# A change to a kernel

A Trainium2 kernel in raw Bass. Each change is traced through the code before it is run; then its result is given, and at the end why.

## The inputs

From the reference program:

~~~python
kernel_name = 'mk_sandwich_d2_jaxref_r8_f634f7'
~~~

The reference program's inputs, by name, type and shape:

~~~text
L0_attn_x: float32 [2, 512, 256]
L0_attn_rms_w: float32 [256]
L0_attn_wq: float32 [256, 256]
L0_attn_bq: float32 [256]
L0_attn_wk: float32 [256, 256]
L0_attn_bk: float32 [256]
L0_attn_wv: float32 [256, 256]
L0_attn_bv: float32 [256]
L0_attn_wo: float32 [256, 256]
L0_attn_bo: float32 [256]
L0_ffn_router_w: float32 [8, 256]
L0_ffn_down_w: float32 [8, 16, 256]
L0_ffn_up_w: float32 [8, 256, 16]
L1_attn_wq: float32 [256, 256]
L1_attn_wk: float32 [256, 256]
L1_attn_wv: float32 [256, 256]
L1_attn_wo: float32 [256, 256]
L1_attn_lq1: float32 [32]
L1_attn_lk1: float32 [32]
L1_attn_lq2: float32 [32]
L1_attn_lk2: float32 [32]
L1_ffn_router_w: float32 [256, 64]
L1_ffn_router_bias: float32 [64]
L1_ffn_wg: float32 [64, 256, 64]
L1_ffn_wu: float32 [64, 256, 64]
L1_ffn_wd: float32 [64, 64, 256]
L1_ffn_swg: float32 [2, 256, 256]
L1_ffn_swu: float32 [2, 256, 256]
L1_ffn_swd: float32 [2, 256, 256]
~~~

## The kernel

This version passes the check below. Parts that the changes do not touch are left out, as marked.

~~~python
from contextlib import ExitStack
import numpy as np
import concourse.bass as bass
from concourse import mybir
P = 128
B, S, D = 2, 512, 256
TOK = B * S
NT = TOK // P
TB = S // P
KT = D // P
HEADS0, HD0 = 16, 16
ROT = HD0 // 2
# ... lines 13 to 20 left out
LAMBDA_INIT = 0.2
NEG = -1.0e30
SLOT = (32, 64)
GROUPS = (4, 8)
CHUNKS = ((0,), (1, 3), (2,))
OFF = {0: 0, 1: 0, 3: S - P, 2: 0}
WIDTH = tuple(max(OFF[j] + S - P * j for j in tiles) for tiles in CHUNKS)
NCH = len(CHUNKS)
QSTEPS = 2 * NCH
QUADS = MAPS // 4
PSLOTS = 4
STEPS = QUADS * QSTEPS
WEIGH_AT = (5, 7, 8)
# ... lines 34 to 57 stand in the diff
TILE_AT = ((0, 1, 2, 3), (0, 6, 7, 8))
NORM_AT, MORE_AT, PARTS_AT, LOW_AT, TURNED_AT, STORE_AT = (1, 1), (1, 2), (2, 2), (2, 3), (2, 5), (3, 5)
OUT1, LN5, ADD5, NORM6, TURN3, ROUTE, ROUTED_EXP = 0, 3, 8, 14, 15, 16, 19
AFTER1 = ROUTED_EXP + 1
def apart(b, i):
    return b == 1 and i < 1
BESIDE01 = {step: (LN1, ADD1) if step == LN1 else (step,) for step in range(PREP) if step <= LAST_STEP and step != ADD1}
BETWEEN = ((1, 0), (0, ADD3), (1, 1), (1, 2), (0, NORM4), (1, 3), (0, TURN2), (1, 4), (0, PREP), (1, 5), (0, PREP + 1),
           (0, PREP + 2), (1, LN1), (0, PREP + 3), (0, PREP + 4), (1, ADD1), (0, PREP + 5), (0, PREP + 6))
PREP_AT = 18
BESIDE10 = {0: (NORM2,), 2: (TURN1,), 4: (INNER,), 5: (EXPS,), 7: (GATED,), 9: (UP,), 10: (LN3,), 12: (ADD3,), 14: (NORM4,), 16: (TURN2,)}
BESIDE10.update({PREP_AT + n: (PREP + n,) for n in range(TILE_AT[1][TB - 1] + STORE_AT[0] + 1)})
BESIDE11 = {step: (step,) for step in range(AFTER1)}
def plan():
    def beside(l, b, stage, b2, steps):
        for step in range(max(LAST_STEP, *steps) + 1):
            if step <= LAST_STEP:
                yield "attend", l, b, step
            for late in steps.get(step, ()):
                yield stage, 0, b2, late
    for step in range(max(LAST_STEP + 1, MAX_STEPS)):
        yield "attend", 0, 0, step
    yield from beside(0, 1, "after0", 0, BESIDE01)
    for b, step in BETWEEN:
# ... lines 82 to 84 left out
    for step in range(AFTER1):
# ... lines 86 to 96 left out
RING = 24
def lead(i):
    return U + i // 6
OWN = NT
MAGIC = 12582912.0
def opening():
    yield "qk", 0
    yield "v", 0
    yield "parts", 0
    yield "qk", 1
    yield "v", 1
    yield "qk", 2
    yield "turn", 0
# ... lines 110 to 119 stand in the diff
            for at, kind, n in between[i]:
                if at == pair:
                    yield kind, n
    yield "again", TB - 1
def build(nc, x, rms_w, wqkv0, bqkv0, wo0, bo0, wrd0, up0, wqkv1, wo1, lvec, router1, rbias1, wgu1, wd1,
          wsgu, wsd, rope, ident_in, mask_in, before_in, out, h_dram, y_dram):
    f32, f32r, bf16, f16 = mybir.dt.float32, mybir.dt.float32r, mybir.dt.bfloat16, mybir.dt.float16
    u32, i32 = mybir.dt.uint32, mybir.dt.int32
    ALU, ACT, AX = mybir.AluOpType, mybir.ActivationFunctionType, mybir.AxisListType
    ctx = ExitStack()
    with ctx:
        def sb(name, shape, dt=f32):
            return ctx.enter_context(nc.sbuf_tensor(name, shape, dt))
        def at(name, offset, shape, dt):
# ... lines 134 to 136 left out
        X = sb("X", [P, NT, D])
        H = sb("H", [P, NT, D])
        XN = sb("XN", [P, NT, D])
        XT = sb("XT", [P, B, KT, S])
        QK = sb("QK", [P, 2, 2 * D])
        RA = sb("RA", [P, 2 * D])
        RB = sb("RB", [P, 2 * D])
        QP0 = sb("QP0", [P, B, TB, 2 * D])
        KP0 = sb("KP0", [P, 2, 2 * D])
        QKP1 = QP0[:, :, :, :].rearrange("p b t c -> p b (t c)").rearrange(
            "p r (a c) -> p r a c", a=2)
        arena = sb("arena", [P, 3 * 8192])
        base = nc.lookup_mloc(arena).addr
# ... lines 150 to 156 stand in the diff
        WD = arena[:, E1 * KT * P:E1 * KT * P + E1 // 2 * D]
        VA = sb("VA", [P, NT, HEADS0, 32])
        V1 = VA[:, :, :, :].rearrange("p t h c -> p t (h c)")[:, :, 0:D]
        OT = sb("OT", [P, 4, S])
        ones32 = sb("ones32", [P, 32])
        ident = sb("ident", [P, P])
        rope_sb = sb("rope_sb", [P, TB, 4, ROT])
        wq_sb = sb("wq_sb", [P, KT, 3 * D])
        wo_sb = sb("wo_sb", [P, KT, D])
        bqkv_sb = sb("bqkv_sb", [P, 3 * D])
        bo_sb = sb("bo_sb", [P, D])
        rms_sb = sb("rms_sb", [P, KT])
        wrd_sb = sb("wrd_sb", [P, KT, E0 + E0 * I0])
# ... lines 170 to 195 left out
        NA, NB = KP0[:, 0, :], KP0[:, 1, :]
        RA0, RB0 = (RA[:, :], RA[:, :]), (RB[:, :], RB[:, :])
        q0 = QP0[:, :, :, :].rearrange("p b t c -> p (b t c)")
# ... lines 199 to 201 left out
        kf = KP0[:, :, :].rearrange("p r c -> p (r c)")
# ... lines 203 to 205 left out
        SG = RB[:, :].rearrange("p (r c) -> p r c", r=4)
        vf = VA[:, :, :, :].rearrange("p t h c -> p (t h c)")
# ... lines 208 to 222 left out
        WSD = QK[:, :, :].rearrange("p a c -> p (a c)").rearrange("p (n c) -> p n c", n=NSB)
# ... lines 224 to 230 left out
        before = sb("before", [P, P], bf16)
# ... lines 232 to 237 left out
        count2, slots2, upto, past, step2 = (bqkv_sb[:, PAIRS * a:PAIRS * (a + 1)] for a in range(5))
        slot0 = bqkv_sb[:, 5 * PAIRS:7 * PAIRS].rearrange("p (g a) -> p g a", a=2)
# ... lines 240 to 249 left out
        spare = bqkv_sb[:, 7 * PAIRS:7 * PAIRS + NTILE]
# ... lines 251 to 259 left out
        PSUM = ctx.enter_context(nc.psum_tensor("PSUM", [P, 8, 512], f32))
        def bank(n, k=1):
            return PSUM[:, n:n + k, :].rearrange("p a c -> p (a c)")
# ... lines 263 to 286 left out
        s_qkve = sem("s_qkve")
        s_ve0 = sem("s_ve0")
        s_ss = sem("s_ss")
        s_rs1 = sem("s_rs1")
        s_ro = sem("s_ro")
        s_hi = sem("s_hi")
        s_hi2 = sem("s_hi2")
        s_pad = sem("s_pad")
        s_tps = sem("s_tps")
        s_tev = sem("s_tev")
        s_mps = sem("s_mps")
        s_mrd = sem("s_mrd")
        s_neg = sem("s_neg")
        s_rqps = sem("s_rqps")
        s_rq = sem("s_rq")
# ... lines 302 to 379 left out
        def tunits(l):
            return [(a, 4 * n) for a in (0, 1) for n in range(GROUPS[l] // 4)]
        MUNITS = [(i, n) for i in range(TB) for n in range(HEADS0)]
        def max_ops(step):
            return [(k, kind, tile, head) for k, (at, kind, tile, head) in enumerate(BESIDE) if at == step]
        def max_bank(k):
            return bank(5 + k % MAX_BANKS)
# ... lines 387 to 390 left out
        def project_banks0(c):
            return (2, 3) if c == 1 else (4, 5)
        def prep_tile(b, step, at):
            for i in range(TB):
                if step == PREP + TILE_AT[b][i] + at[apart(b, i)]:
# ... lines 396 to 404 left out
        def high_parts(sc, did, settle, qp, kp, rq, rk, d):
            did(sc.activation(qp[:, :, 0:d].bitcast(f32r), rq, ACT.Copy))
            did(sc.activation(kp[:, :, 0:d].bitcast(f32r), rk, ACT.Copy))
            did(sc.activation(qp[:, :, d:2 * d].bitcast(f32r), rq, ACT.Copy))
            did(sc.activation(kp[:, :, 2 * d:3 * d].bitcast(f32r), rk, ACT.Copy), s_hi)
        def high_parts1(sc, did, qp, kp, rq, rk, d):
            did(sc.activation(qp[:, :, 0:d].bitcast(f32r), rq, ACT.Copy))
            did(sc.activation(kp[:, :, 0:d].bitcast(f32r), rk, ACT.Copy), s_hi)
# ... lines 413 to 415 left out
        def low_parts(pool, qp, kp, rq, rk, d):
            pool.tensor_tensor(qp[:, :, 2 * d:3 * d], rq, qp[:, :, 0:d], ALU.subtract)
            pool.tensor_tensor(kp[:, :, d:2 * d], rk, kp[:, :, 0:d], ALU.subtract).then_inc(s_pad, 1)
        def parts0(c):
            qp = QP0[:, c // TB, c % TB, :].rearrange("p (h c) -> p h c", c=32)
            kp = KP0[:, c % 2, :].rearrange("p (h c) -> p h c", c=32)
            ra = QK[:, 1, c % 2 * D:(c % 2 + 1) * D].rearrange("p (h f) -> p h f", f=ROT)
            return qp, kp, ra[:, 0:16, :], ra[:, 16:32, :], ROT
        def parts1(c):
            qp = QKP1[:, c % 2, 1, :].rearrange("p (h c) -> p h c", c=64)
            kp = QKP1[:, c % 2, 0, :].rearrange("p (h c) -> p h c", c=64)
            q16 = QK[:, c % 2, :].rearrange("p (m d) -> p m d", d=HH)
            return qp, kp, q16[:, 0:16, :], q16[:, 16:32, :], HH
        def at_step(step):
            q, r = divmod(step, QSTEPS)
            return q, r // 2, r % 2
        def weighs_at(step):
            for r, chunk in zip(WEIGH_AT, range(NCH)):
                q, rest = divmod(step - r, QSTEPS)
# ... lines 435 to 437 left out
        def quad_at(step, at):
            q, rest = divmod(step - at, QSTEPS)
            return q if not rest and 0 <= q < QUADS else None
        def weighed(at, q):
            return NCH * (QUADS * at + q + 1)
        @block.sync
        def _(sp):
            sp.dma_start(X[:, 0:TB, :], x[0:S, :].rearrange("(t p) d -> p t d", p=P)).then_inc(s_x0, 16)
            sp.dma_start(ident[:, :], ident_in).then_inc(s_id, 16)
# ... lines 447 to 449 left out
            sp.dma_start(bqkv_sb[:, :], bqkv0.partition_broadcast(P)).then_inc(s_wc, 16)
# ... lines 451 to 469 left out
            sp.wait_ge(s_tps, 2 * NT + 4 * NT)
# ... lines 471 to 498 left out
        def _(pool):
            pool.memset(unread[:, :], 0.0)
            pool.memset(PR[:, 1, 0, 0:D], 0.0).then_inc(s_zero, 1)
            pool.memset(VA[:, :, :, :], 0.0).then_inc(s_fill, 1)
            pool.memset(KP0[:, :, :], 0.0).then_inc(s_fill, 1)
            pool.memset(QP0[:, :, :, :], 0.0)
            pool.wait_ge(s_fill, 2)
            pool.memset(VA[:, :, :, HD0:HD0 + 1], 1.0)
            pool.memset(KP0[:, :, :].rearrange("p r (h c) -> p r h c", c=32)[:, :, :, 3 * ROT:3 * ROT + 2], 1.0).then_inc(s_pool, 1)
            pool.iota(iota_f[:, :], [[1, E1]], base=0, channel_multiplier=0,
                      allow_small_or_imprecise_dtypes=True)
            pool.iota(iotaf[:, :], [[1, P]], base=1, channel_multiplier=0,
                      allow_small_or_imprecise_dtypes=True)
            pool.iota(tokid[:, :], [[P, NT]], base=-TOK, channel_multiplier=1,
                      allow_small_or_imprecise_dtypes=True)
            pool.iota(spread[:, :], [[1, 1]], base=-TOK, channel_multiplier=TOK // P,
# ... lines 515 to 523 stand in the diff
                tiles = PR[:, (NCH * (QUADS * at + q) + chunk) % PSLOTS, 2 * half:2 * half + 2, :]
                pool.wait_ge(s_p, at * STEPS + step + 1)
                for j in CHUNKS[chunk]:
                    diag = tiles[:, :, OFF[j]:OFF[j] + P]
                    ins = pool.affine_select(diag, diag, [[0, 2], [1, P]], ALU.is_ge, 0.0, base=0, channel_multiplier=-1)
                ins.then_inc(s_mk, 1)
            def after0(b, step):
                if (b, step) == (0, ADD3):
                    pool.wait_ge(s_rqps, 2 * TB)
                    pool.memset(QP0[:, :, :, :], 0.0).then_inc(s_padz, 1)
                i = prep_tile(b, step, LOW_AT)
                if i is not None:
                    c = b * TB + i
# ... lines 537 to 542 stand in the diff
                if stage == "attend":
                    attend(l, b, step)
                elif stage == "after0":
                    after0(b, step)
            for b in range(B):
                pool.wait_ge(s_hd[b], 16)
            pool.wait_ge(s_idx, 1)
            for i in range(NTILE):
                if i == U:
                    pool.wait_ge(s_wk, 1)
                if i >= lead(i):
                    pool.wait_ge(s_tx, i - lead(i) + 1)
                pool.indirect_dma_start(out=XGR[i % RING], out_offset=None, in_=h_dram,
# ... lines 556 to 558 left out
            for j in range(NC):
# ... lines 560 to 567 left out
                elif c == 0:
# ... lines 569 to 578 left out
        def _(pe):
            def turn_tokens(k, b, first):
                pe.wait_ge(s_xn[b], k + 1)
                for kt in range(KT):
                    for i in range(TB):
                        mm = pe.transpose(bank(first + kt)[:, i * P:(i + 1) * P],
                                          XN[:, b * TB + i, kt * P:(kt + 1) * P], ident[:, :])
                mm.then_inc(s_xtps[b], 1)
            def project_qk(b, i, qk):
                for kt in range(KT):
                    pe.matmul(qk, XT[:, b, kt, i * P:(i + 1) * P], wq_sb[:, kt, 0:2 * D],
                              start=(kt == 0), stop=(kt == KT - 1))
            def project_v(b, i, v):
                for kt in range(KT):
                    mm = pe.matmul(v[:, 0:D], XT[:, b, kt, i * P:(i + 1) * P],
                                   wq_sb[:, kt, 2 * D:3 * D], start=(kt == 0), stop=(kt == KT - 1))
                mm.then_inc(s_qkv, 1)
            def turn_padded0(b, i, again):
                c = b * TB + i
                pe.wait_ge(s_pad, c + 1)
                for n, (q, g0) in enumerate(tunits(0)):
                    u = 2 * c + n
                    if u >= 2:
                        pe.wait_ge(s_tev, u - 1)
                    if again and n == 0:
                        pe.wait_ge(s_rq, again)
                    src = QP0[:, b, i, :] if q else KP0[:, c % 2, :]
                    for g in range(4):
                        mm = pe.transpose(turn_bank(c, n)[:, g * P:(g + 1) * P], src[:, g * P:(g + 1) * P], ident[:, :])
                    mm.then_inc(s_tps, 1)
            def maxima(b, i, n, o):
                g, row = slot(0, n)
# ... lines 611 to 616 stand in the diff
                    mm = pe.transpose(o[:, g * P:(g + 1) * P], QP0[:, b, i, g * P:(g + 1) * P], ident[:, :])
                mm.then_inc(s_rqps, 1)
            def weigh(l, b, q, chunk):
                at = 2 * l + b
                c = QUADS * at + q
                pe.wait_ge(s_mk, at * STEPS + QSTEPS * q + 2 * (chunk + 1))
                if c and chunk == 0:
                    pe.wait_ge(s_pve, c if l or c <= QUADS else c - 1)
                for j in CHUNKS[chunk]:
                    for ones in range(1 + l):
                        for k in range(4):
                            m = map_of(l, 4 * q + k)
                            if ones:
                                o, lhs = bank(5), ones32[:, :]
                            elif l:
                                o, lhs = bank(4), V1[:, b * TB + j, m // 2 * HD1:(m // 2 + 1) * HD1]
                            else:
                                o, lhs = weigh_bank(b, q), VA[:, b * TB + j, m, :]
                            mm = pe.matmul(o[32 * k:32 * k + 32, j * P:S], lhs,
                                           PR[:, (NCH * c + chunk) % PSLOTS, k, OFF[j]:OFF[j] + S - j * P],
                                           start=(j == 0), stop=(j == CHUNKS[-1][-1]), tile_position=(0, 32 * k))
                mm.then_inc(s_pv, 1)
            def scores(l, b, step):
                c = (2 * l + b) * STEPS + step
                if c >= 2:
                    pe.wait_ge(s_p, c - 1)
                q, chunk, half = at_step(step)
                for j in CHUNKS[chunk]:
                    for k in (2 * half, 2 * half + 1):
                        g, row = slot(l, map_of(l, 4 * q + k))
                        mm = pe.matmul(bank(k)[:, OFF[j]:OFF[j] + S - j * P], KTr[row:row + SLOT[l], b, g, j * P:(j + 1) * P],
                                       QT[row:row + SLOT[l], b, g, j * P:S], start=True, stop=True)
# ... lines 649 to 654 stand in the diff
                    pe.wait_ge(s_tevk, 2 * TB * (b + 1))
                    pe.wait_ge(s_ve, TB * (b + 1))
                if step < STEPS:
                    scores(l, b, step)
                if l == 0 and b == 0 and step < MAX_STEPS:
                    max_beside(step)
                if weighs_at(step):
                    weigh(l, b, *weighs_at(step))
# ... lines 663 to 676 stand in the diff
                    tiles, at, n = (2 * r, 2 * r + 1), OUT0 + 3 * r, b * TB // 2 + r
                    if step == at:
                        if r == 0:
                            pe.wait_ge(s_pve, 4 * (b + 1))
                        else:
                            pe.wait_ge(s_ont, n)
                            pe.wait_ge(s_woe, n)
                        for t in range(2):
                            for g in range(4):
                                mm = pe.transpose(bank(lo + t)[:, g * P:(g + 1) * P],
                                                  OT[:, g, tiles[t] * P:(tiles[t] + 1) * P], ident[:, :])
                        mm.then_inc(s_otps, 1)
                    if step == at + 1:
                        pe.wait_ge(s_on, n + 1)
                        for kt in range(KT):
                            for t in range(2):
                                mm = pe.transpose(bank(lo)[:, (2 * kt + t) * P:(2 * kt + t + 1) * P],
                                                  XN[:, b * TB + tiles[t], kt * P:(kt + 1) * P], ident[:, :])
                        mm.then_inc(s_ontps, 1)
                    if step == at + 2:
# ... lines 697 to 712 left out
                if step == GATED:
                    pe.wait_ge(s_aw, b + 1)
                    for i in range(TB):
                        mm = pe.transpose(bank(lo)[:, i * P:(i + 1) * P], RB0[b][:, i * P:(i + 1) * P], ident[:, :])
# ... lines 717 to 727 left out
                if i is not None:
# ... lines 729 to 732 left out
                    else:
                        pe.wait_ge(s_qkve1, c)
                        pe.wait_ge(s_ve, c)
                        if apart(b, i - 1):
                            pe.wait_ge(s_tevk, 2 * c)
                            pe.wait_ge(s_tev, 2 * NT + 2 * c)
                    project_qk(b, i, bank(6))
                    project_v(b, i, bank(7))
                i = prep_tile(b, step, TURNED_AT)
                if i is not None:
                    c = b * TB + i
                    pe.wait_ge(s_pad, NT + c + 1)
# ... lines 745 to 748 left out
                    elif i == b:
                        pe.wait_ge(s_p, (b + 2) * STEPS)
                    for half in range(2):
                        for q in range(2):
                            had = 2 * c + half if apart(b, i) and half else 2 * (c - 1) + half + 1
                            if apart(b, i) and not half or i == b and not apart(b, i):
                                had = 0
                            if had and q:
                                pe.wait_ge(s_tev, 2 * NT + had)
                            elif had:
                                pe.wait_ge(s_tevk, had)
                            for g in range(4):
                                mm = pe.transpose(bank(padded_bank(b, i, half, q))[:, g * P:(g + 1) * P],
                                                  QKP1[:, c % 2, q, (4 * half + g) * P:(4 * half + g + 1) * P], ident[:, :])
                            mm.then_inc(s_tps, 1)
            def shared_up(u, parts=(0, 1)):
                if u == 0:
                    pe.wait_ge(s_ws, 32)
                    pe.wait_ge(s_p, 4 * STEPS)
                if u in UP_AFTER and parts[0] == 0:
# ... lines 769 to 774 left out
                for part in parts:
# ... lines 776 to 779 left out
                if parts[-1]:
# ... lines 781 to 787 left out
            def after1(b, step):
                if b:
                    for u in SHARED_AT.get(step, ()):
# ... lines 791 to 816 left out
            turned, again = 0, 0
            for kind, n in opening():
                if kind == "qk":
                    if n < 2:
                        pe.wait_ge(s_xt[n], 1)
                    else:
                        pe.wait_ge(s_qkve, 1 if n == 2 else n)
                    project_qk(n // TB, n % TB, bank(project_banks0(n)[0]))
                if kind == "v":
                    if n >= 2:
                        pe.wait_ge(s_ve0, 1 if n == 2 else n)
                    project_v(n // TB, n % TB, bank(project_banks0(n)[1]))
                if kind == "turn":
                    turn_padded0(n // TB, n % TB, again)
                    turned = n
                if kind == "again":
                    pe.wait_ge(s_tev, 2 * turned + 1)
                    turn_again(0, n, bank(6), n)
                    again = n + 1
                if kind == "pair":
                    if n == 0:
                        pe.wait_ge(s_mask, 16)
                    if n == 1:
                        pe.wait_ge(s_qkve, 2)
                        pe.wait_ge(s_ve0, 2)
                    if n % (HEADS0 // 2) == 0:
                        pe.wait_ge(s_tev, 2 * (n // (HEADS0 // 2)) + 2)
                    if n >= 2:
# ... lines 845 to 853 stand in the diff
            pe.wait_ge(s_rq, TB)
            pe.wait_ge(s_mrd, len(MUNITS))
            for stage, l, b, step in plan():
                if stage == "attend":
                    attend(l, b, step)
                elif stage == "after0":
                    after0(b, step)
                else:
                    after1(b, step)
            shared_up(4, (0,))
            pe.wait_ge(s_oh, B)
            pe.wait_ge(s_gt, AT_ONCE)
# ... lines 866 to 876 left out
            for n in range(NC):
                if n == 8:
                    pe.wait_ge(s_hi0, 1)
                    pe.transpose(bank(7)[0:NC, 2 * P:3 * P], hi[:, :], ident[:, :]).then_inc(s_tmps, 1)
# ... lines 881 to 889 left out
            def columns(tab, top, i):
                _, v = nc.values_load_multi_w_load_instructions(
                    tab[0:1, i:i + 4], engines=[mybir.EngineType.PE], min_val=0, max_val=top,
                    skip_runtime_bounds_check_because="the pair is at most 31")
# ... lines 894 to 898 left out
            def step(i):
                if i < NTILE:
# ... lines 901 to 903 left out
                    for kt in range(KT):
                        mm = pe.transpose(bank(i % 2)[:, kt * P:(kt + 1) * P], XGR[i % RING][:, kt * P:(kt + 1) * P], ident[:, :])
# ... lines 906 to 938 left out
        def _(sc):
            last = [None, 0]
            counts = {}
            def did(ins, s=None):
                s = s or s_ac
                ins.then_inc(s, 1)
                counts[id(s)] = counts.get(id(s), 0) + 1
                last[:] = [s, counts[id(s)]]
            def settle():
                sc.wait_ge(last[0], last[1])
            def root(src, dst, bias, s):
                did(sc.activation(dst, src, ACT.Ln, bias=bias, scale=1.0))
# ... lines 951 to 962 left out
            def store_padded(b, i, turned, q, g0, o):
                sc.wait_ge(s_tps, turned)
                dst = (QT if q else KTr)[:, b, g0:g0 + 4, i * P:(i + 1) * P]
                did(sc.activation(dst, o.rearrange("p (g c) -> p g c", g=4), ACT.Copy), s_tev)
            def store_again(b, i, o, no):
                sc.wait_ge(s_rqps, b * TB + no + 1)
                did(sc.activation(QT[:, b, 0:4, i * P:(i + 1) * P], o.rearrange("p (g c) -> p g c", g=4), ACT.Copy), s_rq)
            def attend(l, b, step):
                at = 2 * l + b
                if step == 0 and at == 1:
                    sc.wait_ge(s_lamd, 1)
                    did(sc.activation(lam_sb[:, 2:4], lam_sb[:, 0:2], ACT.Exp), s_lame)
                if step < STEPS:
                    q, chunk, half = at_step(step)
                    n = NCH * (QUADS * at + q) + chunk
                    sc.wait_ge(s_sc, at * STEPS + step + 1)
# ... lines 979 to 982 left out
                                      scale=0.5 if l == 0 else 4.0), s_p)
                if quad_at(step, SUM_AT) is not None:
                    sums(l, b, quad_at(step, SUM_AT))
                if at == 0 and step < MAX_STEPS:
                    max_beside(step)
            def sums(l, b, q):
                if l:
                    n = b * 4 + q
                    sc.wait_ge(s_pv, weighed(2 + b, q))
                    if n:
                        sc.wait_ge(s_pve, 8 + n)
                    did(sc.activation(NA, bank(5), ACT.Ln))
# ... lines 995 to 1003 stand in the diff
                    if step == OUT0 + 3 * r + 1:
                        sc.wait_ge(s_ontps, b * TB // 2 + r + 1)
                        did(sc.activation(XT[:, b, :, 2 * r * P:2 * (r + 1) * P],
                                          bank(lo).rearrange("p (k c) -> p k c", k=KT), ACT.Copy), s_ont)
                for k, at in ((1, ADD1), (2, NORM2), (3, ADD3), (4, NORM4)):
                    if step == at:
                        rstd_of(k, b)
                if step == TURN1:
                    store_xt(1, b, lo)
                if step == EXPS:
                    sc.wait_ge(s_lmax, b + 1)
                    did(sc.activation(exl[:, :, b * E0:(b + 1) * E0], shl[:, :, b * E0:(b + 1) * E0], ACT.Exp))
# ... lines 1016 to 1026 left out
                if i is not None:
                    c = b * TB + i
                    sc.wait_ge(s_ro, NT + c + 1)
                    if c == 0:
                        sc.wait_ge(s_padz, 1)
                    if c >= 2:
                        sc.wait_ge(s_tps, 2 * NT + 4 * (c - 1))
# ... lines 1034 to 1040 left out
                if i is not None:
                    c = b * TB + i
                    sc.wait_ge(s_qkv, NT + c + 1)
                    if c >= 2:
                        sc.wait_ge(s_pad, NT + c - 1)
# ... lines 1046 to 1049 left out
                    did(sc.activation(QK[:, c % 2, :], bank(6), ACT.Copy), s_qkve1)
                i = prep_tile(b, step, STORE_AT)
                if i is not None:
                    c = b * TB + i
                    for half in range(2):
                        store_padded(b, i, 2 * NT + 4 * c + 2 * half + 2, 1, 4 * half, bank(padded_bank(b, i, half, 1)))
# ... lines 1056 to 1067 left out
            def after1(b, step):
# ... lines 1069 to 1073 left out
                for k, at in ((5, ADD5), (6, NORM6)):
                    if step == at:
# ... lines 1076 to 1093 left out
            for kind, n in opening():
                if kind == "parts":
                    sc.wait_ge(s_ro, n + 1)
                    if n >= 2:
                        sc.wait_ge(s_tps, 2 * (n - 1))
                    high_parts(sc, did, settle, *parts0(n))
                if kind == "turn":
                    for half in range(2):
                        store_padded(n // TB, n % TB, 2 * n + half + 1, *tunits(0)[half], turn_bank(n, half))
                if kind == "again":
                    store_again(0, n, bank(6), n)
            sc.wait_ge(s_zeroed, 16)
            for stage, l, b, step in plan():
                if stage == "attend":
                    attend(l, b, step)
                elif stage == "after0":
# ... lines 1110 to 1128 left out
            def fetch_up(t):
                if t < NTILE:
                    _, ups[t // 4] = nc.values_load_multi_w_load_instructions(
                        TABG[0:1, t:t + 4], engines=[mybir.EngineType.Activation], min_val=0, max_val=(PAIRS - 1) * KT * 2 * P,
                        skip_runtime_bounds_check_because="the pair is at most 31")
# ... lines 1134 to 1172 left out
        def _(dv):
            last = [None, 0]
            counts = {}
            def did(ins, s=None):
                s = s or s_dv
                ins.then_inc(s, 1)
                counts[id(s)] = counts.get(id(s), 0) + 1
                last[:] = [s, counts[id(s)]]
            def settle():
                dv.wait_ge(last[0], last[1])
            def stats(k, b, src):
                for i in range(TB):
                    did(dv.bn_stats(st[:, b * TB + i, :], src[:, b * TB + i, :]))
# ... lines 1186 to 1189 left out
            def normalise(k, b, src, dst, s=None):
                dv.wait_ge(s_rstd[b], k + 1)
                for i in range(TB):
                    t = b * TB + i
                    did(dv.tensor_scalar(dst[:, t, :], src[:, t, :], mv[:, t, 0:1], rstd[:, t:t + 1],
# ... lines 1195 to 1232 left out
            settle()
            for h in range(B):
                t = slice(h * TB, (h + 1) * TB)
                did(dv.tensor_tensor(H[:, t, :], H[:, t, :], bc(bo_sb[:, :], TB), ALU.add))
            dv.wait_ge(s_ld, 64)
            did(dv.tensor_tensor(lv_sb[:, 0:4:2, :], lv_sb[:, 0:4:2, :], lv_sb[:, 1:4:2, :], ALU.mult))
            settle()
            did(dv.tensor_reduce(lam_sb[:, 0:2], lv_sb[:, 0:4:2, :], AX.X, ALU.add), s_lamd)
            dv.wait_ge(s_pool, 2)
            did(dv.tensor_copy(iota16[:, :], iotaf[:, :]))
            did(dv.tensor_copy(place[0:F1, :], iotaf[0:F1, :]))
            did(dv.tensor_scalar(place[F1:2 * F1, :], iotaf[F1:2 * F1, :], -1.0, None, ALU.mult))
# ... lines 1245 to 1255 stand in the diff
                pairs = QK[:, 0, :].rearrange("p (h f t) -> p h f t", f=ROT, t=2)
                ra = QK[:, 1, c % 2 * D:(c % 2 + 1) * D].rearrange("p (h f) -> p h f", f=ROT)
                rb = RT[:, :].rearrange("p (h f) -> p h f", f=ROT)
                did(dv.tensor_tensor(ra, pairs[:, :, :, 0], bc(rope_sb[:, i, 0, :], 32), ALU.mult))
# ... lines 1260 to 1266 stand in the diff
                dv.wait_ge(s_mps, b * len(MUNITS) + m + 1)
                if b or m >= 2:
                    dv.wait_ge(s_mrd, b * len(MUNITS) + m - 1)
                did(dv.tensor_tensor_reduce(MSK[m % 2][:, 0:nk], o[:, 0:nk], MASKQ[:, S - nk:S], op0=ALU.add, op1=ALU.max,
                                            scale=1.0, scalar=NEG, accum_out=mx[:, c, n:n + 1]), s_mrd)
                if last_head:
                    qp = QP0[:, b, i, :].rearrange("p (n c) -> p n c", c=32)
                    settle()
                    did(dv.tensor_scalar(qp[:, :, 3 * ROT].bitcast(f32r), mx[:, c, :], -1.0, None, ALU.mult))
                    settle()
                    did(dv.scalar_tensor_tensor(out=qp[:, :, 3 * ROT + 1], in0=mx[:, c, :], scalar=-1.0,
                                                in1=qp[:, :, 3 * ROT], op0=ALU.mult, op1=ALU.subtract), s_neg)
            def choose(b, E, k, lg, bias):
                src = lgs[:, :, 0:E]
# ... lines 1281 to 1284 left out
                if bias is not None:
                    did(dv.tensor_tensor(src, lg, bias, ALU.add))
# ... lines 1287 to 1318 left out
                    settle()
                    did(dv.tensor_tensor(XT[:, b, G, :], XT[:, b, G, :], NB, ALU.add), s_pve)
            def attend(l, b, step):
                if (l, b, step) == (0, 1, 0):
                    dv.wait_ge(s_lame, 1)
                    did(dv.tensor_tensor(lam_sb[:, 0:1], lam_sb[:, 3:4], lam_sb[:, 2:3], ALU.subtract))
                    settle()
                    did(dv.tensor_scalar(lam_sb[:, 1:2], lam_sb[:, 0:1], -LAMBDA_INIT, None, ALU.add))
                take_at = TAKE_AT if l or b else SUM_AT
                if quad_at(step, take_at) is not None:
                    evacuate(l, b, quad_at(step, take_at))
                if l == 0 and b == 0 and step < MAX_STEPS:
# ... lines 1331 to 1336 stand in the diff
                lo = after0_bank(b, step)
                shift, gate, soft = RA0[b], RB0[b], exl[:, :, b * E0:(b + 1) * E0]
                for r in range(TB // 2):
                    at, n = OUT0 + 3 * r, b * TB // 2 + r
                    if step == at:
                        dv.wait_ge(s_otps, n + 1)
                        settle()
                        did(dv.reciprocal(den[:, :, :], bank(lo, 2).rearrange("p (t h c) -> p t h c", t=2, c=32)[:, :, :, HD0]))
                        settle()
                        for t in range(2):
                            did(dv.tensor_tensor(XN[:, b * TB + 2 * r + t, :].rearrange("p (q k c) -> p q k c", k=4, c=HD0),
                                                 bank(lo + t).rearrange("p (q k c) -> p q k c", q=4, c=32)[:, :, :, 0:HD0],
                                                 den[:, t, :].rearrange("p (q k) -> p q k", q=4).unsqueeze(3).broadcast_to(
                                                     [P, 4, 4, HD0]), ALU.mult), s_on if t else None)
                    if step == at + 2:
# ... lines 1352 to 1399 left out
                if i is not None:
                    c = b * TB + i
                    q16 = QK[:, c % 2, :].rearrange("p (m d) -> p m d", d=HH)
                    dv.wait_ge(s_rs1, c + 1)
                    did(dv.tensor_tensor(q16, q16, rs1[:, c % 2, :].unsqueeze(2).broadcast_to([P, 32, HH]), ALU.mult), s_ro)
# ... lines 1405 to 1407 left out
                    if c >= 2:
                        dv.wait_ge(s_tps, 2 * NT + 4 * (c - 1))
# ... lines 1410 to 1419 left out
                if i is not None:
                    c = b * TB + i
                    for half in range(2):
                        dv.wait_ge(s_tps, 2 * NT + 4 * c + 2 * half + 1)
# ... lines 1424 to 1434 left out
            def after1(b, step):
# ... lines 1436 to 1456 left out
                        did(dv.max(top[:, i, :], idxf[:, i, :]), s_rte if i == TB - 1 else None)
                    settle()
                    did(dv.tensor_tensor(OHB[b], iota_f[:, :].unsqueeze(1).unsqueeze(1).broadcast_to([P, TB, TOPK1, E1]),
                                         top[:, :, 0:TOPK1].unsqueeze(3).broadcast_to([P, TB, TOPK1, E1]), ALU.is_equal))
                    settle()
                    did(dv.tensor_tensor(PRDB[b][:, :, 0:2, :], OHB[b][:, :, 0:2, :], OHB[b][:, :, 2:4, :], ALU.add))
                    settle()
                    with nc.allow_low_precision(reason="zeros and ones"):
                        did(dv.tensor_tensor(MK[:, t, :], PRDB[b][:, :, 0, :], PRDB[b][:, :, 1, :], ALU.add), s_oh)
                if step == ROUTED_EXP and b == 0:
                    dv.wait_ge(s_rex, b + 1)
                    settle()
# ... lines 1469 to 1475 stand in the diff
                    for m in (2 * n, 2 * n + 1):
                        maxima(0, m, *MUNITS[m], bank(m % 4), MUNITS[m][1] == HEADS0 - 1)
            for stage, l, b, step in plan():
                if stage == "attend":
                    attend(l, b, step)
                elif stage == "after0":
                    after0(b, step)
                else:
                    after1(b, step)
            dv.wait_ge(s_rank, 1)
            per_expert = bank(7)[:, 0:E1].rearrange("p (g a) -> p g a", a=2)
            did(dv.tensor_copy(slot0, per_expert))
# ... lines 1488 to 1530 left out
            for g in range(NC // G1):
# ... lines 1532 to 1539 left out
                if g == 1:
                    settle()
                    did(dv.tensor_scalar(ecol[:, 3:4], ecol[:, 1:2], slot0[:, 0, 1:2], next_slot[:, 0:1], ALU.add, ALU.subtract))
                    did(dv.tensor_scalar(ediag[:, 0:NTILE], ident[:, 0:NTILE], ecol[:, 2:3], None, ALU.mult))
# ... lines 1544 to 1549 left out
                if g == 1:
# ... lines 1551 to 1553 left out
                    did(dv.tensor_scalar(ediag[:, NTILE:2 * NTILE], ident[:, 0:NTILE], ecol[:, 3:4], None, ALU.mult), s_ediag)
# ... lines 1555 to 1667 left out
def constants():
    j = np.arange(ROT, dtype=np.float32)
    freqs = (10000.0 ** (j.astype(np.float64) * (-2.0 / HD0))).astype(np.float32)
# ... lines 1671 to 1706 left out
def kernel(**inputs):
# ... lines 1708 to 1711 left out
    aps = [nc.dram_tensor(f"in_{n}", arrays[n].shape, mybir.dt.float32, kind="ExternalInput").ap() for n in _ORDER]
    out = nc.dram_tensor("out_x", (TOK, D), mybir.dt.float32, kind="ExternalOutput").ap()
# ... lines 1714 to 1718 left out
~~~

## The check

Each version is built for the chip and then run in the instruction-level simulator with its race detector on. The run must end, and the outputs must be finite and agree with the reference within bounds. A version can fail by a data race, a semaphore race, a deadlock, NaN or inf, wrong values, a read of memory that it has not written, or a refusal by the build. The simulator fills memory that was never written with NaN and refuses most reads of bytes that still belong to an earlier tile. The race detector takes semaphore waits and drains, with what follows from them, as order. Queue order serves between TensorE's matmuls and transposes, except in the row-tile case below; on another engine it does not order a compute instruction's write after an earlier compute instruction's read, whatever the distance. It also counts as data races, when nothing orders them, two engines on one PSUM bank and 32-partition quadrant, reads included; two matmuls from different row tiles of one tiling mode into one bank and quadrant; and two Pool instructions in which different Q7 cores both read or both write the same 16 partitions, the cores being counted from each operand's start partition. A wait on an engine's compute instruction covers its earlier compute instructions. Most reads of SBUF or PSUM bytes last written under another tensor's name are refused, padding included.

## Change 1, to the kernel above

~~~diff
--- before.py
+++ after.py
@@ -34,24 +34,31 @@
 SUM_AT, TAKE_AT = 9, 10
 LAST_STEP = STEPS - QSTEPS + TAKE_AT
 MAX_BANKS = 3
-TURN_AT = ((9, 3), (17, 2), (25, 1), (26, 0))
-MAX_STEPS = 27
+OPENED = 4
+PROJECT_AT = {4: 0, 5: 2, 6: 5, 7: 8}
+TURNED_STEP = {4: 3, 5: 5, 6: 8, 7: 11}
+AGAIN_AT = {0: 10, 1: 14, 2: 19, 3: 25}
+MAX_PAIRS = ((4, 0), (4, 0), (5, 0), (6, 0), (6, 0), (7, 0), (7, 0), (8, 1), (8, 1), (9, 0), (9, 1), (10, 1), (10, 1),
+             (11, 1), (11, 1), (12, 2), (12, 2), (13, 1), (13, 2), (14, 2), (14, 2), (15, 2), (15, 2), (16, 3), (16, 3),
+             (17, 2), (17, 3), (18, 3), (19, 3), (20, 3), (21, 3), (23, 3))
+MAX_STEPS = 26
 def max_beside_ops():
-    ops, narrow = [], 0
+    ops, done = [], {}
     for step in range(MAX_STEPS):
-        free = 2 - 2 * (step % 2)
-        if step < STEPS:
-            tile, n = TB - 1 - step // 8, step % 8
-            ops += [(step, "max", tile, 4 * (n // 2) + free + a) for a in range(2)]
-            if step % 3 == 2:
-                ops += [(step, "max", 0, 2 * narrow + a) for a in range(2)]
-                narrow += 1
-        ops += [(step, "turn", tile, None) for at, tile in TURN_AT if at == step]
+        ops += [(step, kind, c, None) for c in range(OPENED, NT) if PROJECT_AT[c] == step for kind in ("qk", "v")]
+        ops += [(step, kind, c, None) for c in range(OPENED, NT) if TURNED_STEP[c] == step for kind in ("keys", "queries")]
+        for at, tile in MAX_PAIRS:
+            if at == step:
+                free = 2 - 2 * (step % 2)
+                n = done[tile, free] = done.get((tile, free), -1) + 1
+                ops += [(step, "max", tile, 4 * n + free + a) for a in range(2)]
+        ops += [(step, "again", tile, None) for tile in range(TB) if AGAIN_AT[tile] == step]
     return ops
 BESIDE = max_beside_ops()
+FIRST_HEAD = {tile: min(k for k, op in enumerate(BESIDE) if op[1:3] == ("max", tile)) for tile in range(TB)}
 LAST_HEAD = {tile: max(k for k, op in enumerate(BESIDE) if op[1:3] == ("max", tile)) for tile in range(TB)}
 MAX_NO = [sum(op[1] == "max" for op in BESIDE[:k]) for k in range(len(BESIDE))]
-TURN_NO = [sum(op[1] == "turn" for op in BESIDE[:k]) for k in range(len(BESIDE))]
+AGAIN_NO = [sum(op[1] == "again" for op in BESIDE[:k]) for k in range(len(BESIDE))]
 OUT0, LN1, ADD1, NORM2, TURN1, INNER, EXPS, GATED, UP = 0, 6, 7, 11, 13, 17, 19, 22, 27
 LN3, ADD3, NORM4, TURN2, PREP = 28, 30, 33, 39, 41
 INNERS = E0 + E0 * I0
@@ -110,10 +117,9 @@
     yield "v", 2
     yield "parts", 1
     between = (((0, "turn", 1), (2, "parts", 2), (3, "qk", 3), (4, "v", 3)),
-               ((0, "turn", 2), (1, "again", 0), (1, "parts", 3), (2, "qk", 4), (3, "v", 4), (5, "parts", 4), (6, "qk", 5)),
-               ((0, "v", 5), (0, "turn", 3), (1, "again", 1), (1, "parts", 5), (3, "turn", 4), (3, "qk", 6), (4, "v", 6),
-                (5, "parts", 6), (6, "turn", 5), (7, "qk", 7)),
-               ((0, "v", 7), (1, "again", 2), (1, "parts", 7), (2, "turn", 6), (4, "turn", 7)))
+               ((0, "turn", 2), (1, "again", 0), (1, "parts", 3)),
+               ((0, "turn", 3), (1, "again", 1)),
+               ((1, "again", 2),))
     for i in range(TB):
         for pair in range(HEADS0 // 2):
             yield "pair", HEADS0 // 2 * i + pair
@@ -150,7 +156,7 @@
         QT = at("QT", base, [P, B, 8, S], f32r)
         KTr = at("KTr", base + 4 * 8192, [P, B, 8, S], f32r)
         PR = at("PR", base + 8 * 8192, [P, PSLOTS, 4, S], f32)
-        RT = arena[:, 4 * 4096:4 * 4096 + D]
+        RT = RB[:, 0:D]
         MASKQ = XN[:, TB:TB + 2, :].rearrange("p t c -> p (t c)")
         MSK = [XN[:, 2 * r:2 * r + 2, :].rearrange("p t c -> p (t c)") for r in range(2)]
         WGU = arena[:, 0:E1 * KT * P]
@@ -515,9 +521,14 @@
                       allow_small_or_imprecise_dtypes=True)
             pool.iota(next_slot[:, :], [[1, 1]], base=1, channel_multiplier=P,
                       allow_small_or_imprecise_dtypes=True).then_inc(s_pool, 1)
-            for c in range(NT):
+            for c in range(OPENED):
                 pool.wait_ge(s_hi, c + 1)
                 low_parts(pool, *parts0(c))
+            def low_beside(step):
+                for c in range(OPENED, NT):
+                    if PROJECT_AT[c] + 2 == step:
+                        pool.wait_ge(s_hi, c + 1)
+                        low_parts(pool, *parts0(c))
             def keep_past(l, b, step):
                 at = 2 * l + b
                 q, chunk, half = at_step(step)
@@ -537,6 +548,8 @@
                     pool.wait_ge(s_hi, NT + c + 1)
                     low_parts(pool, *parts1(c))
             def attend(l, b, step):
+                if (l, b) == (0, 0):
+                    low_beside(step)
                 if step < STEPS:
                     keep_past(l, b, step)
             for stage, l, b, step in plan():
@@ -611,6 +624,13 @@
                 nk = (i + 1) * P
                 pe.matmul(o[:, 0:nk], QT[row:row + 32, b, g, i * P:(i + 1) * P], KTr[row:row + 32, b, g, 0:nk],
                           start=True, stop=True).then_inc(s_mps, 1)
+            def turn_part(c, n, o):
+                b, i = divmod(c, TB)
+                pe.wait_ge(s_pad, c + 1)
+                src = QP0[:, b, i, :] if n else KP0[:, c % 2, :]
+                for g in range(4):
+                    mm = pe.transpose(o[:, g * P:(g + 1) * P], src[:, g * P:(g + 1) * P], ident[:, :])
+                mm.then_inc(s_tps, 1)
             def turn_again(b, i, o, no):
                 pe.wait_ge(s_neg, b * TB + no + 1)
                 for g in range(4):
@@ -649,6 +669,8 @@
                 mm.then_inc(s_sc, 1)
             def attend(l, b, step):
                 if step == 0 and l == 0 and b == 1:
+                    pe.wait_ge(s_tev, 2 * NT)
+                    pe.wait_ge(s_ve0, NT)
                     pe.wait_ge(s_rq, 2 * TB)
                 if step == 0 and l == 1:
                     pe.wait_ge(s_tev, 2 * NT + 2 * TB * (b + 1))
@@ -663,14 +685,29 @@
             def max_beside(step):
                 for k, kind, tile, head in max_ops(step):
                     if k >= MAX_BANKS:
-                        if BESIDE[k - MAX_BANKS][1] == "max":
+                        had, n = BESIDE[k - MAX_BANKS][1:3]
+                        if had == "max":
                             pe.wait_ge(s_mrd, len(MUNITS) + MAX_NO[k - MAX_BANKS] + 1)
+                        elif had == "again":
+                            pe.wait_ge(s_rq, TB + AGAIN_NO[k - MAX_BANKS] + 1)
+                        elif had == "qk":
+                            pe.wait_ge(s_qkve, n + 1)
+                        elif had == "v":
+                            pe.wait_ge(s_ve0, n + 1)
                         else:
-                            pe.wait_ge(s_rq, TB + TURN_NO[k - MAX_BANKS] + 1)
+                            pe.wait_ge(s_tev, 2 * n + (2 if had == "queries" else 1))
                     if kind == "max":
+                        if k == FIRST_HEAD[tile]:
+                            pe.wait_ge(s_tev, 2 * (TB + tile) + 2)
                         maxima(1, tile, head, max_bank(k))
+                    elif kind == "again":
+                        turn_again(1, tile, max_bank(k), AGAIN_NO[k])
+                    elif kind == "qk":
+                        project_qk(tile // TB, tile % TB, max_bank(k))
+                    elif kind == "v":
+                        project_v(tile // TB, tile % TB, max_bank(k))
                     else:
-                        turn_again(1, tile, max_bank(k), TURN_NO[k])
+                        turn_part(tile, 1 if kind == "queries" else 0, max_bank(k))
             def after0(b, step):
                 lo = after0_bank(b, step)
                 for r in range(TB // 2):
@@ -845,9 +882,9 @@
                         pe.wait_ge(s_mrd, 2 * (n - 1))
                     for m in (2 * n, 2 * n + 1):
                         maxima(0, *MUNITS[m], bank(m % 4))
-            pe.wait_ge(s_tev, 2 * NT)
-            pe.wait_ge(s_qkve, NT)
-            pe.wait_ge(s_ve0, NT)
+            pe.wait_ge(s_tev, 2 * OPENED)
+            pe.wait_ge(s_qkve, OPENED)
+            pe.wait_ge(s_ve0, OPENED)
             pe.wait_ge(s_const, 2)
             pe.wait_ge(s_w0, 64)
             pe.wait_ge(s_ld, 64)
@@ -995,9 +1032,18 @@
                     settle()
                     did(sc.activation(NA, NA, ACT.Exp, scale=-1.0), s_na)
             def max_beside(step):
+                for c in range(OPENED, NT):
+                    if PROJECT_AT[c] + 1 == step:
+                        sc.wait_ge(s_ro, c + 1)
+                        sc.wait_ge(s_tps, 2 * (c - 1))
+                        high_parts(sc, did, settle, *parts0(c))
                 for k, kind, tile, head in max_ops(step):
-                    if kind == "turn":
-                        store_again(1, tile, max_bank(k), TURN_NO[k])
+                    if kind == "again":
+                        store_again(1, tile, max_bank(k), AGAIN_NO[k])
+                    if kind == "keys":
+                        store_padded(tile // TB, tile % TB, 2 * tile + 1, *tunits(0)[0], max_bank(k))
+                    if kind == "queries":
+                        store_padded(tile // TB, tile % TB, 2 * tile + 2, *tunits(0)[1], max_bank(k))
             def after0(b, step):
                 lo = after0_bank(b, step)
                 for r in range(TB // 2):
@@ -1245,11 +1291,11 @@
             did(dv.tensor_copy(before[:, :], RA[:, 0:P]), s_const)
             dv.wait_ge(s_pool, 1)
             dv.wait_ge(s_wc, 64)
-            def prepare0(b, i):
-                c = b * TB + i
+            def prepare0(c, qk, v):
+                i = c % TB
                 dv.wait_ge(s_qkv, c + 1)
                 settle()
-                did(dv.tensor_tensor(QK[:, 0, :], bank(project_banks0(c)[0]), bqkv_sb[:, 0:2 * D], ALU.add), s_qkve)
+                did(dv.tensor_tensor(QK[:, 0, :], qk, bqkv_sb[:, 0:2 * D], ALU.add), s_qkve)
                 settle()
                 if c >= 2:
                     dv.wait_ge(s_pad, c - 1)
@@ -1260,7 +1306,7 @@
                 did(dv.tensor_tensor(rb, pairs[:, :, :, 1], bc(rope_sb[:, i, 1, :], 32), ALU.mult))
                 settle()
                 did(dv.tensor_tensor(ra, ra, rb, ALU.add), s_ro)
-                did(dv.tensor_tensor(VA[:, c, :, 0:HD0], bank(project_banks0(c)[1])[:, 0:D].rearrange("p (h c) -> p h c", c=HD0),
+                did(dv.tensor_tensor(VA[:, c, :, 0:HD0], v[:, 0:D].rearrange("p (h c) -> p h c", c=HD0),
                                      bqkv_sb[:, 2 * D:3 * D].rearrange("p (h c) -> p h c", c=HD0), ALU.add), s_ve0)
             def maxima(b, m, i, n, o, last_head):
                 nk, c = (i + 1) * P, b * TB + i
@@ -1331,6 +1377,8 @@
                     max_beside(step)
             def max_beside(step):
                 for k, kind, tile, head in max_ops(step):
+                    if kind == "v":
+                        prepare0(tile, max_bank(k - 1), max_bank(k))
                     if kind == "max":
                         maxima(1, MAX_NO[k], tile, head, max_bank(k), k == LAST_HEAD[tile])
             def after0(b, step):
@@ -1469,7 +1517,7 @@
                     weights(b)
             for kind, n in opening():
                 if kind == "parts":
-                    prepare0(n // TB, n % TB)
+                    prepare0(n, bank(project_banks0(n)[0]), bank(project_banks0(n)[1]))
                 if kind == "pair":
                     if n == 0:
                         dv.wait_ge(s_mask, 16)
~~~

### Trace

1. The diff, hunk by hunk.
 - Constants: OPENED=4, new step tables, a new BESIDE list over banks 5 to 7, MAX_STEPS 27 to 26.
 - `opening()`: qk, v, parts and turn of tiles 4 to 7 leave `between`.
 - `RT` moves from the arena (PR slot 0) to `RB[:, 0:D]`.
 - Pool: the opening does four tiles; `low_beside` does the rest at PROJECT_AT+2 (s_hi, s_pad).
 - PE: `turn_part` (s_pad, s_tps); waits in `attend` at (0,1); waits per kind in `max_beside`; pre-plan waits shrink to OPENED.
 - ACT: `max_beside` gains high parts and padded stores.
 - DVE: `prepare0(c, qk, v)` takes its banks as arguments and is called from `max_beside`.

2. The BESIDE list by hand.
 - Step 0: k0 qk4 (bank 5), k1 v4 (bank 6). Step 2: k2 qk5 (7), k3 v5 (5). Step 3: k4 keys4 (6), k5 queries4 (7). Step 4: k6 to k9, maxima of tile 0.
 - Step 5: k10 qk6, k11 v6, k12 keys5, k13 queries5, k14 and k15 maxima. Step 8: k24 qk7, k25 v7, k26 and k27 turn of 6. Step 11: k41 and k42 turn of 7. The last op is k83, again 3, at step 25.
 - Tile 0 has pairs at even steps 4,4,6,6 and odd steps 5,7,7,9, so four of each. Tile 3 has 16,16,18,20 and 17,19,21,23. Tiles 1 and 2 also split four and four, so all 16 heads of each tile appear once.

3. Are banks 5 to 7 safe under `max_beside`? k3 (v5) follows k0 (qk4) and waits s_qkve 5. k14 follows k11 (v6) and waits s_ve0 7. k15 follows k12 (keys5) and waits s_tev 11. k43 follows k40 (again 0) and waits s_rq 4+0+1=5. Each is raised by the reader of that bank. k0 to k2 follow the pre-plan waits s_tev 8, s_qkve 4, s_ve0 4, s_rq 4 and s_mrd 64. The rotation holds.

4. Can the new chain deadlock? qk4 and v4 run at PE step 0, `prepare0(4)` at DVE step 0, high parts at ACT step 1 (s_ro 5, s_tps 6), low parts at Pool step 2 (s_hi 5), keys4 at PE step 3 (s_pad 5). For c=6: DVE step 5, ACT step 6 (s_tps 10, reached by the turn of tile 5-1=4 at step 3), Pool step 7, PE step 8. For c=7: steps 8, 9, 10, 11, with s_tps 12 from step 5. In DVE, `dv.wait_ge(s_pad, c - 1)` asks 6 for c=7, reached at Pool step 4. Every wait points to an earlier step, or to an earlier op of the same step.

5. Counts and buffers. `turn_part` raises s_tps keys first, then queries, so 2c+1 and 2c+2 fit `store_padded`. FIRST_HEAD asks s_tev 10, 12, 14 and 16, stored at steps 3, 5, 8 and 11, before maxima at steps 4, 8, 12 and 16. KP0 half c%2 is rewritten only after s_tps 2(c-1). `RT` had to leave PR, since exps write PR while tiles 4 to 7 are prepared. RB's shown users are later after0 work; some other RB uses stand in left-out lines. LAST_HEAD of tiles 0 to 3 falls at k33, k52, k69 and k82, so s_neg rises in the order the again ops expect.

6. The shortened opening on PE. After each pair the listed events follow:
 - tile 0: turn 1, parts 2, qk 3, v 3;
 - tile 1: turn 2, then after pair 1 again 0 and parts 3;
 - tile 2: turn 3 after pair 0, again 1 after pair 1;
 - tile 3: again 2 after pair 1, and again 3 at the end.
 All four again events write the same place: `turn_again(0, n, bank(6), n)`. ACT reads it by `store_again(0, n, bank(6), n)`, which raises s_rq. Question: what keeps PE from writing bank 6 before ACT has read the previous result?

7. In the old order the guard was in `turn_padded0`: `if again and n == 0: pe.wait_ge(s_rq, again)`. Turns 4 and 5 stood between again 1 and again 2, and turns 6 and 7 between again 2 and again 3. Each later again therefore followed a wait on s_rq.
 - New order, again 0 to again 1: turn 3 intervenes with again=1, so PE waits s_rq 1. Closed.
 - Again 1 to again 2: no turn remains. The again branch waits `pe.wait_ge(s_tev, 2 * turned + 1)`, with turned=3, hence 7. `turn_again` waits `pe.wait_ge(s_neg, b * TB + no + 1)`, hence 3. Neither names s_rq.

8. Do other waits imply the ACT read of again 1?
 - s_tev 7, and the 8 waited for at pair 24, come from the stores of turn 3. ACT runs those before `store_again(0, 1, ...)`, so they say nothing of that later activation.
 - s_neg 3 comes from DVE's maxima of tile 2. DVE waits there on s_mps (PE), s_mrd and its own settle; `prepare0(3)`, the last opening preparation, comes long before. DVE picks up no ACT event after again 1.
 - Pairs 24 and 25 wait s_mrd, DVE's counter again.
 - Pool's opening s_pad depends only on s_hi of tiles 0 to 3, before again 1 on ACT.
 - In the opening's printed branches, s_rq is waited on only in `turn_padded0`; `pe.wait_ge(s_rq, TB)` comes after the whole opening, too late.
 So the transposes of again 2 write bank 6, all partitions, bytes 0 to 2047, with no order after ACT's read of again 1's result there. Again 3 stands likewise to again 2.

9. The Trainium skill's PSUM page says the hardware does not arbitrate: a TensorE write beside a ScalarE read on one bank and quadrant is a collision, and such accesses need semaphore guarding by bank and quadrant. About eight pairs of maxima lie between again 1 and again 2, so in time the read will probably have ended, but elapsed time is not order to the detector. TensorE queue order covers only its own two writes, not ACT's read.

10. Other places. At (0,1) step 0 PE waits s_tev 16, s_ve0 8 and s_rq 8, so batch 1's QT, KTr and VA are ready. Sync's waits before reloading `wq_sb` stand in left-out lines.

11. Weighing. The deferred chain is consistently guarded and points to no hang or wrong count. The opening lost the turns that carried the s_rq wait, leaving bank 6 written by PE against an unordered ACT read on every schedule. Forecast: the race detector reports a data race on PSUM bank 6 at again 2.

Verdict before the run: it fails with a data race (chance of passing: 5 in 100).

### Result

The version failed with a data race.

~~~text
PsumBankConflict: PSUM bank conflict (core 0): PE WRITE(PSUM) and the earlier Activation READ(PSUM) both use PSUM bank 6, partitions 0-31, and nothing orders them: the earlier instruction is Activation instruction #38 and engine PE is only synchronized with Activation instructions through #37.
Prior Instruction I-4636 : ACT Activation wait:S[s_rqps]>=2 out=[dt.float32r@QT_49_set+128:[[8192, 128], [512, 4], [1, 128]]] in=[dt.float32@PSUM_set+3072:[[4096, 128], [1, 512]], 0, 1, 0] func=ActivationFunctionType.Copy  update:S[s_rq]++1
Current Instruction I-1412 :  PE Matmult wait:S[s_neg]>=3 out=[dt.float32@PSUM_set+3072:[[4096, 128], [1, 128]]] in=[dt.float32@ident_set:[[128, 128], [1, 128]], dt.float32@QP0_set+1024:[[4096, 128], [1, 128]]] start_tensor_calc=True stop_tensor_calc=True is_transpose=True tile_size=(128, 128) tile_position=(0, 0) 
~~~

## Trying a fix

Steps 7 and 8 found this fault. Activation #38 (I-4636, `s_rqps`>=2, raising `s_rq`) is the read of again 1; I-1412, waiting `s_neg`>=3, is again 2, which knows Activation only through #37. The `again` branch itself must wait on `s_rq`, covering again 3 too.

~~~diff
--- before.py
+++ after.py
@@ -869,4 +869,6 @@
                 if kind == "again":
                     pe.wait_ge(s_tev, 2 * turned + 1)
+                    if again:
+                        pe.wait_ge(s_rq, again)
                     turn_again(0, n, bank(6), n)
                     again = n + 1
~~~

Again 1, 2 and 3 now wait for `s_rq` 1, 2 and 3, each raised by the read of the previous again's result in bank 6. Activation needs nothing later from PE to reach those reads, so no cycle arises. The remaining risk lies in what the early stop hid: the deferred tiles, the new home of `RT` in `RB`, and left-out waits before weights are reloaded. The printed counts of the deferred chain agree, so a pass is likelier than not. Chance of passing: 77 in 100.

The patched version passed the check.

The run confirms that the waits order PE after each read of bank 6 and cause no deadlock; the patched version was not run on a chip. The patch cures the fault and keeps all of the change. It gives up only PE's freedom to start again 2 or again 3 before the previous copy ends. At again 1 the wait is redundant, since turn 3 already waited for `s_rq` 1. No other printed place needs mending.

## Why change 1 failed

A PSUM bank and 32-partition quadrant that another engine reads may be written again only once waits, directly or through other engines, order the write after that read; a wait on that engine's earlier stores does not cover a later copy. Before the change, `pe.wait_ge(s_rq, again)` in `turn_padded0` protected bank 6, through turns 3, 4 and 6; the change kept only turn 3 in the opening.

By the Trainium skill's PSUM page, a TensorE write overlapping a ScalarE read on one bank and quadrant is a hardware error.

On a chip. Eight pairs of maxima lie between, so an overlap is unlikely but not excluded; not run.

The trace in hindsight. The forecast before the run was right. Steps 7 and 8 decided it, and they hold: the only `s_rq` wait in the opening's printed branches sat in `turn_padded0`, and the waits left at again 2 imply nothing about the later copy.

Recounted: k83 is the last operation, the last heads fall at k33, k52, k69 and k82, and pairs 18 to 25 make the eight of step 9. Again 3, the second instance that step 6 asks about and step 8 names, comes after the point where the failing run stopped; the patched version's wait covers it with `s_rq` 3. Its passing run shows no checker fault in the deferred chain of steps 3 to 5, nor in the left-out lines that steps 5 and 10 set aside.

To carry over. When work is moved out of an issue sequence, list the semaphore waits that go with it and check whether the work left behind relied on them; here the wait freeing bank 6 for the next "again" lived inside the moved turns.
